# A change to a kernel

A Trainium2 kernel in raw Bass. Each change is traced through the code before it is run; then its result is given, and at the end why.

## The inputs

From the reference program:

~~~python
kernel_name = 'mk_early_fusion_d4_tok_img1024_r4_9e746f'
~~~

The reference program's inputs, by name, type and shape:

~~~text
x: float32 [16, 3, 96, 96]
txt: float32 [16, 77, 256]
L0_tok_W1: float32 [768, 256]
L0_tok_b1: float32 [256]
L0_tok_W2: float32 [256, 256]
L0_tok_b2: float32 [256]
L0_attn_W_dt: float32 [256, 256]
L0_attn_b_dt: float32 [256]
L0_attn_W_B: float32 [16, 256]
L0_attn_W_C: float32 [16, 256]
L0_attn_D_param: float32 [256]
L0_attn_A_log: float32 [256, 16]
L0_attn_gamma: float32 [256]
L0_attn_beta: float32 [256]
L0_ffn_gate_w: float32 [15, 256]
L0_ffn_fc1_w: float32 [15, 512, 256]
L0_ffn_fc1_b: float32 [15, 512]
L0_ffn_geglu_mult: float32 [15, 256]
L0_ffn_fc2_w: float32 [15, 256, 256]
L0_ffn_fc2_b: float32 [15, 256]
L0_ffn_s_fc1_w: float32 [1024, 256]
L0_ffn_s_fc1_b: float32 [1024]
L0_ffn_s_geglu_mult: float32 [512]
L0_ffn_s_fc2_w: float32 [256, 512]
L0_ffn_s_fc2_b: float32 [256]
L1_attn_W_f: float32 [768, 256]
L1_attn_b_f: float32 [768]
L1_attn_W_down: float32 [256, 384]
L1_ffn_W_fc: float32 [1024, 256]
L1_ffn_ln_w: float32 [1024]
L1_ffn_ln_b: float32 [1024]
L1_ffn_W_proj: float32 [256, 1024]
L2_attn_W_theta: float32 [64, 256]
L2_attn_W_phi: float32 [64, 256]
L2_attn_W_g: float32 [256, 256]
L2_ffn_w_gate: float32 [1024, 256]
L2_ffn_w_up: float32 [1024, 256]
L2_ffn_w_down: float32 [256, 1024]
L3_attn_params: float32 [16, 136]
L3_attn_Wv: float32 [256, 256]
L3_attn_bv: float32 [256]
L3_attn_Wo: float32 [256, 256]
L3_attn_bo: float32 [256]
L3_ffn_w_router: float32 [256, 8]
L3_ffn_w1: float32 [8, 256, 1024]
L3_ffn_b1: float32 [8, 1024]
L3_ffn_w2: float32 [8, 1024, 256]
L3_ffn_b2: float32 [8, 256]
~~~

## The kernel

This version passes the check below. Parts that the changes do not touch are left out, as marked.

~~~python
import numpy as np
import concourse.bass as bass
from concourse import mybir
from contextlib import ExitStack
F32 = mybir.dt.float32
F16 = mybir.dt.float16
I32 = mybir.dt.int32
U32 = mybir.dt.uint32
ALU = mybir.AluOpType
ACT = mybir.ActivationFunctionType
AX = mybir.AxisListType
NB = 16
L = 113
LP = 36
D = 256
KC = D // 128
GB = 4
NG = NB // GB
GT = GB * L
T = NB * L
WS = 64.0
ROWS = ((0, 112), (112, 1))
EPS = 1e-5
# ... lines 24 to 29 left out
class Chain:
    def __init__(self, eng, sem, base=0):
        self.eng, self.sem, self.base, self.n = eng, sem, base, 0
    def step(self, ins):
        ins.then_inc(self.sem, 1)
        self.n += 1
        self.eng.wait_ge(self.sem, self.base + self.n)
class Stage:
    available, resting = [], []
    def __init__(self, nc, name):
        self.nc, self.name, self.ctx, self.sems = nc, name, ExitStack(), []
    def __enter__(self):
        return self
    def sb(self, name, shape, dt=F32):
        return self.ctx.enter_context(self.nc.sbuf_tensor(f"{self.name}_{name}", shape, dt))
    def ps(self, name, shape, dt=F32):
        return self.ctx.enter_context(self.nc.psum_tensor(f"{self.name}_{name}", shape, dt))
    def sem(self, name):
        number = Stage.available.pop(0)
        self.sems.append(self.nc.alloc_semaphore(f"{self.name}_{name}", number))
        return self.sems[-1]
# ... lines 51 to 60 left out
def split_weights(st, core, loads, again=()):
# ... lines 62 to 66 left out
    hi_done = st.sem("weights_hi")
# ... lines 68 to 83 left out
    def __init__(self, nc):
        self.nc, self.ctx = nc, ExitStack()
    def sb(self, name, shape, dt=F32):
        return self.ctx.enter_context(self.nc.sbuf_tensor(name, shape, dt, side="right"))
# ... lines 88 to 90 left out
    def __init__(self, st, tag, loads):
        self.loads = loads
        self.buf = [st.sb(f"{tag}_{load[0]}_f32", list(load[1].shape)) for load in loads]
        self.landed = [st.sem(f"{tag}_{load[0]}_landed") for load in loads]
        self.hi_done = st.sem(f"{tag}_hi")
# ... lines 96 to 98 left out
    def high(self, act, n):
        act.wait_ge(self.landed[n], 16)
        act.activation(self.loads[n][2], self.buf[n][:], ACT.Copy, scale=WS).then_inc(self.hi_done, 1)
    def low(self, dve, n):
        dve.wait_ge(self.hi_done, n + 1)
        dve.scalar_tensor_tensor(self.loads[n][3], self.buf[n][:], WS, self.loads[n][2], ALU.mult, ALU.subtract)
# ... lines 105 to 130 left out
        dram, out, scale = self.mats[i]
# ... lines 132 to 138 left out
        cols = slice(h * n, (h + 1) * n)
# ... lines 140 to 153 left out
    FC = 4
    def __init__(self, early):
        FC = self.FC
        self.s1_hi, self.s1_lo = (early.sb(f"shared_{n}", [128, KC, 2 * FC * 128], F16) for n in ("s1_hi", "s1_lo"))
        self.s2_hi, self.s2_lo = (early.sb(f"shared_{n}", [128, FC, D], F16) for n in ("s2_hi", "s2_lo"))
        self.b1 = early.sb("shared_b1", [128, 2 * FC])
        self.b2_hi, self.b2_lo = early.sb("shared_b2_hi", [1, D], F16), early.sb("shared_b2_lo", [1, D], F16)
class GruWeights:
    EC = 3
    def __init__(self, early):
        EC = self.EC
        self.wf_hi, self.wf_lo = (early.sb(f"gru_{n}", [128, KC, 2 * EC * 128], F16) for n in ("wf_hi", "wf_lo"))
        self.wd_hi, self.wd_lo = (early.sb(f"gru_{n}", [128, EC, D], F16) for n in ("wd_hi", "wd_lo"))
        self.bf, self.nbf = early.sb("gru_bf", [128, 2 * EC]), early.sb("gru_nbf", [128, 2 * EC])
class GeluWeights:
    FC, HF = 8, 1024
    def __init__(self, early):
        self.wq, self.wp = early.sb("bg_wq", [128, KC, self.HF], F16), early.sb("bg_wp", [128, self.FC, D], F16)
        self.scales = early.sb("bg_scales", [128, 2])
        self.lnw, self.lnb = early.sb("bg_lnw", [128, self.FC]), early.sb("bg_lnb", [128, self.FC])
class LinearWeights:
    Z = 64
    def __init__(self, early):
        self.wt_hi, self.wt_lo = (early.sb(f"la_{n}", [128, KC, self.Z], F16) for n in ("wt_hi", "wt_lo"))
        self.wg_hi, self.wg_lo = (early.sb(f"la_{n}", [128, KC, self.Z + D], F16) for n in ("wg_hi", "wg_lo"))
class GluWeights:
    FC, HF = 8, 1024
    def __init__(self, early):
        self.wg, self.wu = (early.sb(f"glu_{n}", [128, KC, self.HF], F16) for n in ("wg", "wu"))
        self.wd = early.sb("glu_wd", [128, self.FC, D], F16)
        self.scales = early.sb("glu_scales", [128, 3])
# ... lines 185 to 198 left out
        self.d, self.w, self.g, FC = d, w, g, w.FC
# ... lines 200 to 204 left out
        self.bg = Ternary(st, "bg", [(d["w_fc"], flat(g.wq), g.scales[:, 0:1]), (d["w_proj"], flat(g.wp), g.scales[:, 1:2])],
                          lambda dve, out, tot, inv: dve.tensor_scalar(out, tot, inv, 1e-6, ALU.mult, ALU.add), 1)
# ... lines 207 to 263 left out
        self.d, self.gru = d, gru
# ... lines 265 to 286 left out
    def __init__(self, st, d, glu, mha):
        self.mha = mha
        self.glu = Ternary(st, "glu", [(d["w_gate"], flat(glu.wg), glu.scales[:, 0:1]),
                                       (d["w_up"], flat(glu.wu), glu.scales[:, 1:2]),
                                       (d["w_dn"], flat(glu.wd), glu.scales[:, 2:3])],
                           lambda dve, out, tot, inv: dve.tensor_scalar(out, tot, inv, 1e-5, ALU.mult, ALU.max), 3)
        self.row, self.heads = st.sb("row", [128, 1], I32), st.sb("heads", [128, mha.H], F16)
        self.numbered, self.masks, self.made = st.sem("numbered"), st.sem("row_masks"), st.sem("spread_made")
# ... lines 295 to 298 left out
        mha, MS = self.mha, 64.0
        pool.iota(self.row[:], pattern=[[0, 1]], base=0, channel_multiplier=1).then_inc(self.numbered, 1)
        self.glu.set_ones(pool)
        ch = Chain(pool, self.made)
        ch.step(pool.memset(self.heads[:], 0.0))
        for half in range(8):
# ... lines 305 to 312 left out
        mha = self.mha
# ... lines 314 to 359 left out
        b1 = st.sb("b1", [128, KC])
# ... lines 361 to 414 left out
                def step(at):
                    copy_tokens(at)
                    mw.low(dve, at)
# ... lines 418 to 444 left out
        six = st.sb("six", [L, NB, 6])
        s, dd, sd = st.sb("s", [L, NB]), st.sb("dd", [L, NB]), st.sb("sd", [L, NB])
        var = st.sb("var", [L, NB])
        counted, chain_sem = st.sem("counted"), st.sem("chain")
        var_ready, sd_ready = st.sem("var_ready"), st.sem("sd_ready")
# ... lines 450 to 466 left out
    me, m2e, mo, m2o = six[:, :, 1], six[:, :, 2], six[:, :, 4], six[:, :, 5]
# ... lines 468 to 473 left out
def stage_features(nc, core, name, src, affine=None, full=None, rows=None):
    with Stage(nc, name) as st:
        xr = [st.sb(f"xr{u}", [L, GB, D]) for u in range(2)]
        tp = [[st.ps(f"tp{u}{c}", [128, 512]) for c in range(KC)] for u in range(2)]
        normed, tp_ready, hi_done = st.sem("normed"), st.sem("tp_ready"), st.sem("hi_done")
# ... lines 479 to 485 left out
        with nc.Block() as block:
# ... lines 487 to 538 left out
            if rows is not None:
                @block.gpsimd
                def _(pool):
                    for i in range(NG // 2):
                        for u in range(2):
                            pool.wait_ge(row_hi, i * 2 + (u + 1))
                            pool.tensor_tensor(parts[u][:, :, 1, :], xr[u][:], parts[u][:, :, 0, :],
                                               ALU.subtract).then_inc(row_lo, 1)
                @block.sync
                def _(sp):
                    table = rows.rearrange("(g b t) n -> g t b n", b=GB, t=L)
                    with sp.Fori(0, NG // 2) as i:
                        for u in range(2):
                            sp.wait_ge(row_lo, i * 2 + (u + 1))
                            group = table[bass.ds(i * 2 + u, 1)].rearrange("a t b n -> (a t) b n")
                            split = parts[u][:].rearrange("p b a n -> p b (a n)").bitcast(F32)
                            for r, n in ROWS:
# ... lines 556 to 561 stand in the diff
        six = st.sb("six", [L, NB, 6])
        s, dd, sd, var = (st.sb(n, [L, NB]) for n in ("s", "dd", "sd", "var"))
        prod = [st.sb(f"prod{j}", [L, GB // 2, D]) for j in range(2)]
        landed, normed, counted = st.sem("skip_landed"), st.sem("normed"), st.sem("counted")
        chain_sem, pool_mul, pool_add = st.sem("chain"), st.sem("pool_mul"), st.sem("pool_add")
        var_ready, sd_ready = st.sem("var_ready"), st.sem("sd_ready")
        with nc.Block() as block:
# ... lines 569 to 572 left out
            def _(dve):
                for b in range(NB):
                    dve.tensor_scalar(core.xn[:, b, :], core.h[:, b, :], core.mean[:, b:b + 1], core.rstd[:, b:b + 1],
                                      ALU.subtract, ALU.mult).then_inc(normed, 1)
# ... lines 577 to 604 left out
def need(eng, sem, value):
    if not isinstance(value, int) or value > 0:
        eng.wait_ge(sem, value)
# ... lines 608 to 613 left out
        row, low = st.sb("row", [128, 1], I32), st.sb("low", [128, 1])
# ... lines 615 to 717 left out
    R = 4
    UN = KC * NS
    with Stage(nc, "scan") as st:
        bx, hs, ch = ([st.sb(f"{n}{r}", [128, GT]) for r in range(R)] for n in ("bx", "hs", "ch"))
        ct, yt = ([st.sb(f"{n}{r}", [128, GT]) for r in range(2)] for n in ("ct", "yt"))
        pb, py = ([st.ps(f"{n}{j}", [128, 512]) for j in range(2)] for n in ("pb", "py"))
# ... lines 724 to 763 left out
                def turn(q, c):
                    pe.wait_ge(y_out, q * KC + (c + 1))
                    need(pe, added, q * KC + c)
                    for j in range(GB):
                        last = pe.transpose(pt[0:L, j, :], yt[c][:, j * L:(j + 1) * L], core.ident[:])
                    last.then_inc(turned, 1)
# ... lines 770 to 840 left out
    def __init__(self, i, c, n=4):
        self.i, self.c, self.n, self.j = i, c, n, i * n + c
# ... lines 843 to 853 left out
class Moe:
    def __init__(self, name, experts, picks, in_chunks, hid_chunks, gelu, mult, norm):
        self.name, self.E, self.K, self.NF, self.FH = name, experts, picks, in_chunks, hid_chunks
        self.gelu, self.mult, self.norm = gelu, mult, norm
        self.blocks = (picks * T + 127 * experts) // 128
        self.blocks += 1 - self.blocks % 2
        self.words = -(-self.blocks // PACK)
        self.halves = 2 if KC * in_chunks * 128 > 1024 else 1
        self.steps = experts * self.halves
    def buffers(self, nc, ctx, weights):
        def sb(name, shape, dt, ctx=ctx):
            return ctx.enter_context(nc.sbuf_tensor(f"{self.name}_{name}", shape, dt))
        self.b1 = sb("b1", [128, self.E, self.NF], F32)
# ... lines 867 to 873 left out
        self.rows = nc.dram_tensor(f"{self.name}_rows", [T, D], F32, kind="Internal").ap()
# ... lines 875 to 888 left out
        self.landed, self.hi_done, self.lo_done = ([st.sem(f"w_{n}{p}") for p in range(depth)]
                                                   for n in ("landed", "hi", "lo"))
# ... lines 891 to 917 left out
    def high(self, act, at):
        b, uses = at.of(self.depth)
        act.wait_ge(self.landed[b], uses * 16 + 16)
        for dst, src, g in self.parts(at, self.w1h, self.w2h):
            ins = act.activation(dst, src.rearrange("p (a n) -> p a n", a=1), ACT.Copy if g is None
                                 else ACT.Identity, scale=WS if g is None else g)
        ins.then_inc(self.hi_done[b], 1)
# ... lines 925 to 982 left out
        chain_sem, places = st.sem("chain"), st.sem("places")
# ... lines 984 to 1156 left out
def stage_experts(nc, core, m, prepare=None):
    N, NF, FH = m.blocks, m.NF, m.FH
    with Stage(nc, m.name + "x") as st:
        two, three, four = range(2), range(3), range(4)
# ... lines 1161 to 1163 left out
        b1 = [st.sb(f"b1{p}", [128, 1, NF]) for p in two]
        gate = [st.sb(f"gate{p}", [128, FH, 128]) for p in two] if m.gelu else None
        act32 = [st.sb(f"a{p}", [128, FH, 128]) for p in two]
        a_hi, a_lo = ([st.sb(f"{n}{r}", [128, FH, 128], F16) for r in three] for n in ("ah", "al"))
# ... lines 1168 to 1170 left out
        py = [st.ps(f"py{p}", [128, 512]) for p in two]
        idx_ready, gathered, turned = ([st.sem(f"{n}{p}") for p in four] for n in ("idx_ready", "gathered", "turned"))
        xb_ready, h_ready, b1_ready, gate_ready, a_ready, hi_ready, lo_ready, y_ready, y_out, stored = (
            [st.sem(f"{n}{p}") for p in two] for n in (
                "xb_ready", "h_ready", "b1_ready", "gate_ready", "a_ready", "hi_ready", "lo_ready", "y_ready",
                "y_out", "stored"))
# ... lines 1177 to 1197 left out
                def step(at):
                    gather(at + 3)
                    bias(at)
# ... lines 1201 to 1323 left out
                def low(n):
                    p, r = n % 2, n % 3
                    dve.wait_ge(a_ready[p], n // 2 + 1)
                    dve.wait_ge(hi_ready[p], n // 2 + 1)
                    if n >= 3:
                        dve.wait_ge(y_ready[(n - 3) % 2], (n - 3) // 2 + 1)
                    dve.tensor_tensor(a_lo[r][:], act32[p][:], a_hi[r][:], ALU.subtract).then_inc(lo_ready[p], 1)
# ... lines 1331 to 1360 left out
class Combine:
    def __init__(self, st, m):
        self.m = m
# ... lines 1364 to 1372 stand in the diff
            for k in range(m.K):
                pool.indirect_dma_start(self.got[j][k][:], None, m.out[:, :],
                                        bass.IndirectOffsetOnAxis(ap=m.slot[:, b, k:k + 1], axis=0)
                                        ).then_inc(self.gathered[j], 16)
# ... lines 1377 to 1388 left out
def stage_combine(nc, core, m, out):
    with Stage(nc, m.name + "c") as st:
        combine = Combine(st, m)
        stored = st.sem("stored")
        rows = out.rearrange("b t d -> t b d")
        with nc.Block() as block:
            @block.sync
            def _(sp):
                for q in range(NG):
                    sp.wait_ge(combine.added, (q + 1) * GB)
# ... lines 1399 to 1406 left out
            def _(dve):
                for b in range(NB):
                    combine.add(dve, core, b // GB, b % GB)
def stage_shared(nc, core, d, m, w, middle):
    FC = w.FC
# ... lines 1412 to 1421 stand in the diff
            "x_ready", "g_ready", "gated", "a_ready", "hi_ready", "lo_ready"))
        o_ready, o_free = ([st.sem(f"{n}{p}") for p in two] for n in ("o_ready", "o_free"))
        combine = Combine(st, m)
        with nc.Block() as block:
            @block.sync
            def _(sp):
# ... lines 1428 to 1451 stand in the diff
                        tok = slice(j * L, (j + 1) * L)
                        for f in range(FC):
                            mm3(pe, po[p][:], a_hi[q % 2][:, f, tok], a_lo[q % 2][:, f, tok], s2_hi[:, f, :],
                                s2_lo[:, f, :], f == 0, False)
                        pe.matmul(po[p][:], core.ones16[0:1, 0:L], b2_hi[:], start=False, stop=False)
                        pe.matmul(po[p][:], core.ones16[0:1, 0:L], b2_lo[:], start=False,
                                  stop=True).then_inc(o_ready[p], 1)
# ... lines 1459 to 1466 stand in the diff
                    n = q * FC + f
                    act.wait_ge(a_ready, n + 1)
                    if f == 0 and q >= 2:
                        act.wait_ge(o_ready[0], (q - 1) * 2)
                        act.wait_ge(o_ready[1], (q - 1) * 2)
                    act.activation(a_hi[q % 2][:, f, :], a32[n % R][:], ACT.Copy).then_inc(hi_ready, 1)
                for q in range(NG):
                    for f in range(FC):
                        n = q * FC + f
# ... lines 1476 to 1487 stand in the diff
                    n = q * FC + f
                    dve.wait_ge(hi_ready, n + 1)
# ... lines 1490 to 1502 stand in the diff
                        dve.wait_ge(x_ready, n + 1)
# ... lines 1504 to 1518 stand in the diff
    with Stage(nc, "gru") as st:
# ... lines 1520 to 1525 stand in the diff
        pk, px = ([st.ps(f"{n}{p}", [128, 512]) for p in two] for n in ("pk", "px"))
        po = [st.ps(f"po{p}", [L, D]) for p in two]
        edges = st.sem("edges")
        k_ready, x_ready, sig_ready, sum_ready, drive_ready, scanned, hi_ready, lo_ready = (
            st.sem(n) for n in ("k_ready", "x_ready", "sig_ready", "sum_ready", "drive_ready", "scanned",
                                "hi_ready", "lo_ready"))
        o_ready, o_free = ([st.sem(f"{n}{p}") for p in two] for n in ("o_ready", "o_free"))
        N = NG * EC
        unit = lambda n: divmod(n, EC)
        groups = lambda t: t.rearrange("p (b t) -> p b t", t=L)
        with nc.Block() as block:
# ... lines 1537 to 1539 left out
            @block.gpsimd
            def _(pool):
# ... lines 1542 to 1548 stand in the diff
                    pe.wait_ge(lo_ready, q * EC + EC)
                    for j in tiles:
                        p2 = j % 2
                        need(pe, o_free[p2], q * 2 + j // 2)
                        for k in range(EC):
                            last = mm3(pe, po[p2][:], h_hi[q % 2][:, k, j, 1:LS], h_lo[q % 2][:, k, j, 1:LS],
                                       wd_hi[:, k, :], wd_lo[:, k, :], k == 0, k == EC - 1)
                        last.then_inc(o_ready[p2], 1)
                for n in range(N):
# ... lines 1558 to 1561 left out
                    for out, ee, sem in ((pk[p], e, k_ready), (px[p], EC + e, x_ready)):
                        for k in range(KC):
                            last = mm3(pe, out[:, 0:GT], wf_hi[:, k, ee * 128:(ee + 1) * 128],
                                       wf_lo[:, k, ee * 128:(ee + 1) * 128], core.xt_hi[:, k, cols],
                                       core.xt_lo[:, k, cols], k == 0, k == KC - 1)
# ... lines 1567 to 1574 stand in the diff
                def gates(n):
                    e, p = n % EC, n % 2
                    act.wait_ge(k_ready, n + 1)
                    need(act, scanned, n - 1)
                    act.activation(keep[p][:, :, 1:LS], groups(pk[p][:, 0:GT]), ACT.Sigmoid, bias=nbf[:, e:e + 1],
                                   scale=-1.0 / WS)
                    act.activation(zg[p][:], pk[p][:, 0:GT], ACT.Sigmoid, bias=bf[:, e:e + 1], scale=1.0 / WS)
                    act.wait_ge(x_ready, n + 1)
                    act.activation(sx[p][:], px[p][:, 0:GT], ACT.Sigmoid, bias=bf[:, EC + e:EC + e + 1],
                                   scale=1.0 / WS)
                    act.activation(rx[p][:], px[p][:, 0:GT], ACT.Relu, bias=bf[:, EC + e:EC + e + 1],
                                   scale=1.0 / WS).then_inc(sig_ready, 1)
                def round_state(n):
                    q, e = unit(n)
                    act.wait_ge(scanned, n + 1)
                    if e == 0:
                        need(act, o_ready[0], q * 2 - 2)
                        need(act, o_ready[1], q * 2 - 2)
                    act.activation(h_hi[q % 2][:, e, :, :], hs[n % 2][:], ACT.Copy).then_inc(hi_ready, 1)
                gates(0)
# ... lines 1595 to 1601 stand in the diff
                def scan(n):
                    p = n % 2
# ... lines 1604 to 1613 left out
                def split(n):
                    q, e = unit(n)
                    dve.wait_ge(hi_ready, n + 1)
                    dve.tensor_tensor(h_lo[q % 2][:, e, :, :], hs[n % 2][:], h_hi[q % 2][:, e, :, :],
                                      ALU.subtract).then_inc(lo_ready, 1)
                def add(q, tiles):
                    for j in tiles:
                        p2, b = j % 2, q * GB + j
# ... lines 1622 to 1627 stand in the diff
                    if q and e == 2:
# ... lines 1629 to 1643 stand in the diff
    with Stage(nc, "bgm") as st:
        two = range(2)
        g = [st.sb(f"g{p}", [L, HF]) for p in two]
        gn = [st.sb(f"gn{p}", [L, GB, HF]) for p in two]
        six, mv, rs = st.sb("six", [L, 2, 6]), st.sb("mv", [L, 2]), st.sb("rs", [L, 1])
        half = st.sb("half", [L, 1])
        full = [st.sb(f"full{p}", [128, GT]) for p in two]
# ... lines 1651 to 1666 stand in the diff
                        hidden(q, u, j)
# ... lines 1668 to 1683 stand in the diff
                    p = j % 2
                    need(pe, gelu_done, q * GB + (j - 1))
                    tok = bass.ds(q * GT + j * L, L)
# ... lines 1687 to 1694 left out
                def features(q, u, f):
                    if f == 0:
                        pe.wait_ge(normed, q * GB + GB)
                    need(pe, full_ready, q * FC + (f - 1))
                    for j in range(GB):
                        last = pe.transpose(pt[f % 2][:, j * L:(j + 1) * L], gn[u][:, j, f * 128:(f + 1) * 128],
# ... lines 1701 to 1716 stand in the diff
                    p = j % 2
                    act.wait_ge(h_ready, q * GB + (j + 1))
                    need(act, normed, q * GB + (j - 1))
# ... lines 1720 to 1734 stand in the diff
                    p, n = j % 2, q * GB + j
# ... lines 1736 to 1740 left out
                    dve.bn_stats(six[:, 1, :], g[p][:, 512:1024]).then_inc(stats, 1)
                    wait_alone(dve, core, stats, n + 1)
                    dve.bn_aggr(mv[:], six[:].rearrange("p a n -> p (a n)")).then_inc(aggr, 1)
                    dve.wait_ge(aggr, n + 1)
                    dve.tensor_scalar(mv[:, 1:2], mv[:, 1:2], EPS, None, ALU.add).then_inc(eps_added, 1)
                def normalize(q, u, j):
                    n = q * GB + j
                    dve.wait_ge(pow_ready, n + 1)
                    dve.tensor_scalar(gn[u][:, j, :], g[j % 2][:], mv[:, 0:1], rs[:],
                                      ALU.subtract, ALU.mult).then_inc(normed, 1)
                    dve.wait_ge(normed, n + 1)
                def features(q, u, f):
                    dve.wait_ge(hi_ready, q * FC + (f + 1))
# ... lines 1754 to 1763 stand in the diff
                        if 0 < q <= NG:
                            features(q - 1, 1 - q % 2, j * 2)
                        if q < NG:
# ... lines 1767 to 1774 stand in the diff
    with Stage(nc, "la") as st:
        wt_hi, wt_lo, wg_hi, wg_lo = w.wt_hi, w.wt_lo, w.wg_hi, w.wg_lo
        th_hi, th_lo = (st.sb(n, [Z, GT], F16) for n in ("th_hi", "th_lo"))
        two = range(2)
# ... lines 1779 to 1781 left out
        ppg, pm, po = ([st.ps(f"{n}{p}", [s, 512]) for p in two] for n, s in (("ppg", L), ("pm", Z), ("po", L)))
        th_ready, th_high, th_split = st.sem("th_ready"), st.sem("th_high"), st.sem("th_split")
        g_ready, g_high, g_split, m_ready, m_high, m_split, o_ready, o_free = (
            [st.sem(f"{n}{p}") for p in two] for n in (
                "g_ready", "g_high", "g_split", "m_ready", "m_high", "m_split", "o_ready", "o_free"))
# ... lines 1787 to 1843 left out
                def add(q, j):
                    p = j % 2
                    dve.wait_ge(o_ready[p], q * 2 + (j // 2 + 1))
                    b = bass.ds(q * GB + j, 1)
                    dve.tensor_tensor(core.h[:, b, :], po[p][:, 0:D].unsqueeze(1), core.h[:, b, :],
                                      ALU.add).then_inc(o_free[p], 1)
# ... lines 1850 to 1866 left out
    FC, HF = 8, 1024
# ... lines 1868 to 1877 left out
            normed, chain_sem, rounded, t_ready = (st.sem(n) for n in ("normed", "chain", "rounded", "t_ready"))
# ... lines 1879 to 1929 left out
            pg, pu = ([st.ps(f"{n}{p}", [L, 512]) for p in two] for n in ("pg", "pu"))
            pt = [st.ps(f"pt{p}", [128, FC, 128], F16) for p in two]
            po = [st.ps(f"po{p}", [L, D]) for p in two]
            g_ready, silu_done, gu_done = st.sem("g_ready"), st.sem("silu_done"), st.sem("gu_done")
            chain_sem, quant = st.sem("chain"), st.sem("quant")
# ... lines 1935 to 1965 left out
                    def step(at):
                        halves(at.j + 1)
                        turn(at)
                        down(at + -1)
# ... lines 1970 to 2026 left out
                    def add(at):
                        (p, before), b = at.of(2), bass.ds(at.j, 1)
                        dve.wait_ge(o_ready[p], before + 1)
                        dve.scalar_tensor_tensor(core.h[:, b, :], po[p][:].unsqueeze(1), dq[p][:], core.h[:, b, :],
                                                 ALU.mult, ALU.add).then_inc(o_free[p], 1)
# ... lines 2032 to 2038 left out
def stage_attention(nc, core, d, m, w):
    H, HD = 16, 16
    HG = 4
    MS = 64.0
# ... lines 2043 to 2046 left out
        two = range(2)
# ... lines 2048 to 2050 left out
        unit = st.sb("unit", [L, 2, 48], F16)
# ... lines 2052 to 2302 left out
                def add(j):
                    dve.wait_ge(out_ready, j + 1)
                    b = bass.ds(j, 1)
                    dve.scalar_tensor_tensor(core.h[:, b, :], pvo[:, 1, :].unsqueeze(1), 1.0 / WS, core.h[:, b, :],
                                             ALU.mult, ALU.add).then_inc(h_added, 1)
# ... lines 2308 to 2342 left out
        sb = lambda n, s, dt=F32: ctx.enter_context(nc.sbuf_tensor(f"ssm_{n}", s, dt))
# ... lines 2344 to 2355 left out
def program(nc, d, out):
    Stage.available, Stage.resting = list(nc.free_semaphores), []
    with ExitStack() as ctx:
        core = Core()
        def sb(name, shape, dt=F32):
            return ctx.enter_context(nc.sbuf_tensor(name, shape, dt))
        core.h = sb("h", [L, NB, D])
        core.xt_hi, core.xt_lo = sb("xt_hi", [128, KC, T], F16), sb("xt_lo", [128, KC, T], F16)
        core.ident, core.ident16 = sb("ident", [128, 128]), sb("ident16", [128, 128], F16)
        core.ones16, core.eps = sb("ones16", [128, 128], F16), sb("eps", [128, 1])
        core.mean, core.rstd = sb("mean", [L, NB]), sb("rstd", [L, NB])
        core.gate = nc.alloc_semaphore("gate", Stage.available.pop(0))
        stage_constants(nc, core)
        moe0, moe3 = Moe("m0", 15, 3, 4, 2, True, True, True), Moe("m3", 8, 1, 8, 8, False, False, False)
        with ExitStack() as first:
# ... lines 2371 to 2379 left out
            mha = AttentionWeights(w_mha)
            gru, gelu, linear = GruWeights(w_mid), GeluWeights(w_mid), LinearWeights(w_mid)
            shared = SharedWeights(w_shared)
            stage_experts(nc, core, moe0, lambda st: PrepareShared(st, d, shared, gelu))
            weights.close()
# ... lines 2385 to 2396 stand in the diff
        w_mid.free()
        with ExitStack() as last:
            moe3.buffers(nc, last, last)
            stage_norm_stats(nc, core, "mhas", core.h)
            stage_features(nc, core, "mhaf", core.h)
# ... lines 2402 to 2424 left out
    rows, cols = np.tril_indices(HD)
# ... lines 2426 to 2493 left out
~~~

## The check

Each version is built for the chip and then run in the instruction-level simulator with its race detector on. The run must end, and the outputs must be finite and agree with the reference within bounds. A version can fail by a data race, a semaphore race, a deadlock, NaN or inf, wrong values, a read of memory that it has not written, or a refusal by the build. The simulator fills memory that was never written with NaN and refuses most reads of bytes that still belong to an earlier tile.

## Change 1, to the kernel above

~~~diff
--- before.py
+++ after.py
@@ -556,6 +556,69 @@
                                 sp.dma_start(group[r:r + n], split[r:r + n]).then_inc(stored[u], 16)
                     for u in range(2):
                         sp.wait_ge(stored[u], 16 * len(ROWS) * (NG // 2))
+class NextFeatures:
+    def __init__(self, st, core, banks):
+        self.core, self.banks = core, banks
+        self.six = st.sb("nx_six", [L, NB, 6])
+        self.s, self.dd, self.var, self.nmean, self.rstd, self.shift, self.half = (
+            st.sb(f"nx_{n}", [L, NB]) for n in ("s", "dd", "var", "nmean", "rstd", "shift", "half"))
+        self.xr = [st.sb(f"nx_xr{u}", [L, GB, D]) for u in range(2)]
+        self.tp = [st.ps(f"nx_tp{u}", [128, 512]) for u in range(banks)]
+        self.half_set, self.counted, self.chain, self.var_ready, self.raised, self.rstd_ready = (
+            st.sem(f"nx_{n}") for n in ("half_set", "counted", "chain", "var_ready", "raised", "rstd_ready"))
+        self.normed, self.turned, self.hi_done, self.lo_done = (
+            st.sem(f"nx_{n}") for n in ("normed", "turned", "hi_done", "lo_done"))
+    def begin(self, pool):
+        pool.memset(self.half[:], -0.5).then_inc(self.half_set, 1)
+    def stats(self, dve, b):
+        dve.bn_stats(self.six[:, b, :], self.core.h[:, b, :]).then_inc(self.counted, 1)
+    def moments(self, dve, q):
+        g = slice(q * GB, (q + 1) * GB)
+        me, m2e, mo, m2o = (self.six[:, g, i] for i in (1, 2, 4, 5))
+        s, dd, var, nmean = (t[:, g] for t in (self.s, self.dd, self.var, self.nmean))
+        dve.wait_ge(self.counted, (q + 1) * GB)
+        ch = Chain(dve, self.chain, q * 4)
+        dve.tensor_tensor(s, me, mo, ALU.add)
+        ch.step(dve.tensor_tensor(dd, me, mo, ALU.subtract))
+        dve.tensor_scalar(nmean, s, -0.5, None, ALU.mult)
+        ch.step(dve.tensor_tensor(dd, dd, dd, ALU.mult))
+        ch.step(dve.scalar_tensor_tensor(var, dd, D / 4.0, m2e, ALU.mult, ALU.add))
+        ch.step(dve.tensor_tensor(var, var, m2o, ALU.add))
+        dve.tensor_scalar(var, var, 1.0 / D, EPS, ALU.mult, ALU.add).then_inc(self.var_ready, 1)
+    def scale(self, pool, q):
+        g = slice(q * GB, (q + 1) * GB)
+        if q == 0:
+            pool.wait_ge(self.half_set, 1)
+        pool.wait_ge(self.var_ready, q + 1)
+        pool.tensor_tensor(self.rstd[:, g], self.var[:, g], self.half[:, g], ALU.pow).then_inc(self.raised, 1)
+        pool.wait_ge(self.raised, q + 1)
+        pool.tensor_tensor(self.shift[:, g], self.nmean[:, g], self.rstd[:, g], ALU.mult).then_inc(self.rstd_ready, 1)
+    def normalise(self, act, q):
+        act.wait_ge(self.rstd_ready, q + 1)
+        need(act, self.turned, (q - 1) * KC)
+        for j in range(GB):
+            b = q * GB + j
+            act.activation(self.xr[q % 2][:, j, :], self.core.h[:, b, :], ACT.Identity, bias=self.shift[:, b:b + 1],
+                           scale=self.rstd[:, b:b + 1]).then_inc(self.normed, 1)
+    def turn(self, pe, q, c):
+        n = q * KC + c
+        pe.wait_ge(self.normed, (q + 1) * GB)
+        need(pe, self.lo_done, n + 1 - self.banks)
+        for j in range(GB):
+            last = pe.transpose(self.tp[n % self.banks][:, j * L:(j + 1) * L], self.xr[q % 2][:, j, c * 128:(c + 1) * 128],
+                                self.core.ident[0:L, 0:L])
+        last.then_inc(self.turned, 1)
+    def high(self, act, q, c):
+        n = q * KC + c
+        act.wait_ge(self.turned, n + 1)
+        act.activation(self.core.xt_hi[:, c, q * GT:(q + 1) * GT], self.tp[n % self.banks][:, 0:GT],
+                       ACT.Copy).then_inc(self.hi_done, 1)
+    def low(self, dve, q, c):
+        n = q * KC + c
+        cols = slice(q * GT, (q + 1) * GT)
+        dve.wait_ge(self.hi_done, n + 1)
+        dve.tensor_tensor(self.core.xt_lo[:, c, cols], self.tp[n % self.banks][:, 0:GT], self.core.xt_hi[:, c, cols],
+                          ALU.subtract).then_inc(self.lo_done, 1)
 def stage_norm_twice(nc, core, d_row):
     with Stage(nc, "twice") as st:
         skip = st.sb("skip", [L, D])
@@ -1364,9 +1427,9 @@
         self.got = [[st.sb(f"got{j}{k}", [128, D]) for k in range(m.K)] for j in range(GB)]
         self.gathered = [st.sem(f"gathered{j}") for j in range(GB)]
         self.added, self.picks_added = st.sem("added"), st.sem("picks_added")
-    def gather(self, pool, core):
+    def gather(self, pool, core, batches=range(NB)):
         m = self.m
-        for b in range(NB):
+        for b in batches:
             j = b % GB
             if b >= GB:
                 wait_alone(pool, core, self.added, b - GB + 1)
@@ -1412,10 +1475,11 @@
     with Stage(nc, "shared") as st:
         s1_hi, s1_lo, s2_hi, s2_lo, b1, b2_hi, b2_lo = w.s1_hi, w.s1_lo, w.s2_hi, w.s2_lo, w.b1, w.b2_hi, w.b2_lo
         middle = middle(st)
-        two, R = range(2), 3
+        two, R, RP = range(2), 3, 2
+        nx = NextFeatures(st, core, 2)
         gate, a32 = ([st.sb(f"{n}{r}", [128, GT]) for r in range(R)] for n in ("gate", "a32"))
         a_hi, a_lo = ([st.sb(f"{n}{p}", [128, FC, GT], F16) for p in two] for n in ("a_hi", "a_lo"))
-        px, pg = ([st.ps(f"{n}{r}", [128, 512]) for r in range(R)] for n in ("px", "pg"))
+        px, pg = ([st.ps(f"{n}{r}", [128, 512]) for r in range(RP)] for n in ("px", "pg"))
         po = [st.ps(f"po{p}", [L, D]) for p in two]
         assert FC == GB
         x_ready, g_ready, gated, a_ready, hi_ready, lo_ready = (st.sem(n) for n in (
@@ -1428,24 +1492,28 @@
                 middle.on_sync(sp)
             @block.gpsimd
             def _(pool):
-                combine.gather(pool, core)
+                nx.begin(pool)
+                combine.gather(pool, core, range(3 * GB))
+                nx.scale(pool, 0)
+                combine.gather(pool, core, range(3 * GB, NB))
+                for q in range(1, NG):
+                    nx.scale(pool, q)
             @block.tensor
             def _(pe):
                 def features(q):
                     cols = slice(q * GT, (q + 1) * GT)
                     for f in range(FC):
                         n = q * FC + f
-                        if n >= R:
-                            pe.wait_ge(a_ready, n - R + 1)
-                        for out, ff, sem in ((pg[n % R], FC + f, g_ready), (px[n % R], f, x_ready)):
+                        need(pe, a_ready, n - RP + 1)
+                        for out, ff, sem in ((pg[n % RP], FC + f, g_ready), (px[n % RP], f, x_ready)):
                             for k in range(KC):
                                 last = mm3(pe, out[:, 0:GT], s1_hi[:, k, ff * 128:(ff + 1) * 128],
                                            s1_lo[:, k, ff * 128:(ff + 1) * 128], core.xt_hi[:, k, cols],
                                            core.xt_lo[:, k, cols], k == 0, k == KC - 1)
                             last.then_inc(sem, 1)
-                def outputs(q):
+                def outputs(q, tiles=range(GB)):
                     pe.wait_ge(lo_ready, q * FC + FC)
-                    for j in range(GB):
+                    for j in tiles:
                         p = j % 2
                         if q or j >= 2:
                             pe.wait_ge(o_free[p], q * 2 + j // 2)
@@ -1459,8 +1527,16 @@
                 features(0)
                 for q in range(1, NG):
                     features(q)
+                    if q >= 2:
+                        for c in range(KC):
+                            nx.turn(pe, q - 2, c)
                     outputs(q - 1)
-                outputs(NG - 1)
+                outputs(NG - 1, (0, 1))
+                for c in range(KC):
+                    nx.turn(pe, NG - 2, c)
+                outputs(NG - 1, (2, 3))
+                for c in range(KC):
+                    nx.turn(pe, NG - 1, c)
             @block.scalar
             def _(act):
                 def high(q, f):
@@ -1476,12 +1552,21 @@
                         act.wait_ge(g_ready, n + 1)
                         if n >= R:
                             act.wait_ge(a_ready, n - R + 1)
-                        act.activation(gate[n % R][:], pg[n % R][:, 0:GT], ACT.Gelu, bias=b1[:, FC + f:FC + f + 1],
+                        act.activation(gate[n % R][:], pg[n % RP][:, 0:GT], ACT.Gelu, bias=b1[:, FC + f:FC + f + 1],
                                        scale=1.0 / WS).then_inc(gated, 1)
                         if f:
                             high(q, f - 1)
                         middle.on_scalar(act, n)
+                        if q >= 2 and f == 2:
+                            nx.normalise(act, q - 2)
                     high(q, FC - 1)
+                    if q >= 2:
+                        for c in range(KC):
+                            nx.high(act, q - 2, c)
+                for q in (NG - 2, NG - 1):
+                    nx.normalise(act, q)
+                    for c in range(KC):
+                        nx.high(act, q, c)
             @block.vector
             def _(dve):
                 def low(q, f):
@@ -1490,13 +1575,18 @@
                     dve.tensor_tensor(a_lo[q % 2][:, f, :], a32[n % R][:], a_hi[q % 2][:, f, :],
                                       ALU.subtract).then_inc(lo_ready, 1)
                     combine.add(dve, core, q, f)
-                def add(q):
-                    for j in range(GB):
+                def add(q, tiles=range(GB)):
+                    for j in tiles:
                         p, b = j % 2, q * GB + j
                         dve.wait_ge(combine.added, b + 1)
                         dve.wait_ge(o_ready[p], q * 2 + (j // 2 + 1))
                         dve.scalar_tensor_tensor(core.h[:, b, :], po[p][:], 1.0 / (WS * WS), core.h[:, b, :],
                                                  ALU.mult, ALU.add).then_inc(o_free[p], 1)
+                def measure(q):
+                    for j in range(GB):
+                        dve.wait_ge(o_free[j % 2], q * 2 + j // 2 + 1)
+                        nx.stats(dve, q * GB + j)
+                    nx.moments(dve, q)
                 for q in range(NG):
                     for f in range(FC):
                         n = q * FC + f
@@ -1504,15 +1594,26 @@
                         dve.wait_ge(gated, n + 1)
                         if n >= R:
                             dve.wait_ge(lo_ready, n - R + 1)
-                        dve.scalar_tensor_tensor(a32[n % R][:], px[n % R][:, 0:GT], b1[:, f:f + 1], gate[n % R][:],
+                        dve.scalar_tensor_tensor(a32[n % R][:], px[n % RP][:, 0:GT], b1[:, f:f + 1], gate[n % R][:],
                                                  ALU.add, ALU.mult).then_inc(a_ready, 1)
                         if f:
                             low(q, f - 1)
                         middle.on_vector(dve, n)
                     low(q, FC - 1)
+                    if q >= 2:
+                        for c in range(KC):
+                            nx.low(dve, q - 2, c)
                     if q:
                         add(q - 1)
-                add(NG - 1)
+                        measure(q - 1)
+                for j in range(GB):
+                    add(NG - 1, (j,))
+                    if j == 1:
+                        for c in range(KC):
+                            nx.low(dve, NG - 2, c)
+                measure(NG - 1)
+                for c in range(KC):
+                    nx.low(dve, NG - 1, c)
 def stage_gru(nc, core, d, w, late):
     EC = w.EC
     LS = L + 1
@@ -1520,6 +1621,7 @@
         wf_hi, wf_lo, wd_hi, wd_lo, bf, nbf = w.wf_hi, w.wf_lo, w.wd_hi, w.wd_lo, w.bf, w.nbf
         late = late(st)
         two = range(2)
+        nx = NextFeatures(st, core, 1)
         keep, drive, hs = ([st.sb(f"{n}{p}", [128, GB, LS]) for p in two] for n in ("keep", "drive", "hs"))
         zg, sx, rx = ([st.sb(f"{n}{p}", [128, GT]) for p in two] for n in ("zg", "sx", "rx"))
         h_hi, h_lo = ([st.sb(f"{n}{p}", [128, EC, GB, LS], F16) for p in two] for n in ("h_hi", "h_lo"))
@@ -1542,7 +1644,10 @@
                 for p in two:
                     pool.memset(keep[p][:, :, 0:1], 0.0).then_inc(edges, 1)
                     pool.memset(drive[p][:, :, 0:1], 0.5).then_inc(edges, 1)
+                nx.begin(pool)
                 late.on_pool(pool)
+                for q in range(NG):
+                    nx.scale(pool, q)
             @block.tensor
             def _(pe):
                 def outputs(q, tiles):
@@ -1567,8 +1672,15 @@
                         last.then_inc(sem, 1)
                     if q and e:
                         outputs(q - 1, (0, 1) if e == 1 else (2, 3))
+                    if q >= 2 and e:
+                        nx.turn(pe, q - 2, e - 1)
                     late.on_tensor(pe, n)
-                outputs(NG - 1, (0, 1, 2, 3))
+                outputs(NG - 1, (0, 1))
+                for c in range(KC):
+                    nx.turn(pe, NG - 2, c)
+                outputs(NG - 1, (2, 3))
+                for c in range(KC):
+                    nx.turn(pe, NG - 1, c)
             @block.scalar
             def _(act):
                 act.wait_ge(edges, 4)
@@ -1595,7 +1707,19 @@
                 for n in range(1, N):
                     gates(n)
                     round_state(n - 1)
+                    q, e = unit(n)
+                    if q >= 2 and e == 0:
+                        nx.normalise(act, q - 2)
+                    if q >= 2 and e == 2:
+                        nx.high(act, q - 2, 0)
+                    if q >= 3 and e == 0:
+                        nx.high(act, q - 3, 1)
                 round_state(N - 1)
+                nx.high(act, NG - 3, 1)
+                for q in (NG - 2, NG - 1):
+                    nx.normalise(act, q)
+                    for c in range(KC):
+                        nx.high(act, q, c)
             @block.vector
             def _(dve):
                 dve.wait_ge(edges, 4)
@@ -1622,6 +1746,11 @@
                         dve.wait_ge(o_ready[p2], q * 2 + (j // 2 + 1))
                         dve.scalar_tensor_tensor(core.h[:, b, :], po[p2][:], 1.0 / WS, core.h[:, b, :],
                                                  ALU.mult, ALU.add).then_inc(o_free[p2], 1)
+                def measure(q):
+                    for j in range(GB):
+                        dve.wait_ge(o_free[j % 2], q * 2 + j // 2 + 1)
+                        nx.stats(dve, q * GB + j)
+                    nx.moments(dve, q)
                 for n in range(N):
                     q, e = unit(n)
                     p = n % 2
@@ -1629,15 +1758,28 @@
                         add(q - 1, (0, 1))
                     if q >= 2 and e == 0:
                         add(q - 2, (2, 3))
+                        measure(q - 2)
                     dve.wait_ge(sig_ready, n + 1)
                     dve.scalar_tensor_tensor(rx[p][:], sx[p][:], 0.5, rx[p][:], ALU.min, ALU.add).then_inc(sum_ready, 1)
                     scan(n)
                     if n:
                         split(n - 1)
+                    if q >= 2 and e == 2:
+                        nx.low(dve, q - 2, 0)
+                    if q >= 3 and e == 0:
+                        nx.low(dve, q - 3, 1)
                     late.on_vector(dve, n)
                 split(N - 1)
+                nx.low(dve, NG - 3, 1)
                 add(NG - 2, (2, 3))
-                add(NG - 1, (0, 1, 2, 3))
+                measure(NG - 2)
+                add(NG - 1, (0, 1))
+                for c in range(KC):
+                    nx.low(dve, NG - 2, c)
+                add(NG - 1, (2, 3))
+                measure(NG - 1)
+                for c in range(KC):
+                    nx.low(dve, NG - 1, c)
 def stage_bit_gelu(nc, core, d, w):
     FC, HF = 8, 1024
     wq, wp, lnw, lnb = w.wq, w.wp, w.lnw, w.lnb
@@ -1651,16 +1793,17 @@
         a_hi, a_lo = ([st.sb(f"{n}{p}", [128, FC, GT], F16) for p in two] for n in ("a_hi", "a_lo"))
         ph = [st.ps(f"ph{p}", [L, HF]) for p in two]
         pt = [st.ps(f"pt{p}", [128, 512]) for p in two]
-        po = [st.ps(f"po{p}", [L, D]) for p in two]
+        po = st.ps("po", [L, D])
+        nx = NextFeatures(st, core, 1)
         pow_ready, half_made = st.sem("pow_ready"), st.sem("half_made")
         h_ready, gelu_done, stats, aggr, normed = (st.sem(n) for n in (
             "h_ready", "gelu_done", "stats", "aggr", "normed"))
         eps_added = st.sem("eps_added")
         t_ready, hi_ready, full_ready, lo_ready = (st.sem(n) for n in (
             "t_ready", "hi_ready", "full_ready", "lo_ready"))
-        o_ready, o_free = ([st.sem(f"{n}{p}") for p in two] for n in ("o_ready", "o_free"))
-        def pipeline(hidden, features, outputs):
-            for q in range(NG + 2):
+        o_ready, o_free = st.sem("o_ready"), st.sem("o_free")
+        def pipeline(hidden, features, outputs, following):
+            for q in range(NG + 3):
                 u = q % 2
                 for j in range(GB):
                     if q < NG:
@@ -1668,16 +1811,23 @@
                     if 0 < q <= NG:
                         for f in range(j * FC // GB, (j + 1) * FC // GB):
                             features(q - 1, 1 - u, f)
-                    if q >= 2:
+                    if 2 <= q < NG + 2:
                         outputs(q - 2, u, j)
+                    if q >= 3:
+                        following(q - 3, j)
         with nc.Block() as block:
             @block.gpsimd
             def _(pool):
                 pool.memset(half[:], -0.5).then_inc(half_made, 1)
+                nx.begin(pool)
                 pool.wait_ge(half_made, 1)
-                with pool.Fori(0, NB) as b:
+                for b in range(NB):
                     pool.wait_ge(eps_added, b + 1)
                     pool.tensor_tensor(rs[:], mv[:, 1:2], half[:], ALU.pow).then_inc(pow_ready, 1)
+                    if b == NB - GB:
+                        nx.scale(pool, 0)
+                for q in range(1, NG):
+                    nx.scale(pool, q)
             @block.tensor
             def _(pe):
                 def hidden(q, u, j):
@@ -1701,16 +1851,17 @@
                                             core.ident[0:L, 0:L])
                     last.then_inc(t_ready, 1)
                 def outputs(q, u, j):
-                    p = j % 2
                     pe.wait_ge(lo_ready, q * FC + FC)
-                    need(pe, o_free[p], q * 2 + j // 2)
+                    need(pe, o_free, q * GB + j)
                     tok = slice(j * L, (j + 1) * L)
                     for f in range(FC):
-                        pe.matmul(po[p][:], a_hi[u][:, f, tok], wp[:, f, :], start=f == 0, stop=False)
-                        last = pe.matmul(po[p][:], a_lo[u][:, f, tok], wp[:, f, :], start=False,
-                                         stop=f == FC - 1)
-                    last.then_inc(o_ready[p], 1)
-                pipeline(hidden, features, outputs)
+                        pe.matmul(po[:], a_hi[u][:, f, tok], wp[:, f, :], start=f == 0, stop=False)
+                        last = pe.matmul(po[:], a_lo[u][:, f, tok], wp[:, f, :], start=False, stop=f == FC - 1)
+                    last.then_inc(o_ready, 1)
+                def following(q, j):
+                    if j >= 2:
+                        nx.turn(pe, q, j - 2)
+                pipeline(hidden, features, outputs, following)
             @block.scalar
             def _(act):
                 def hidden(q, u, j):
@@ -1720,15 +1871,19 @@
                     act.activation(g[p][:], ph[p][:], ACT.Gelu).then_inc(gelu_done, 1)
                 def features(q, u, f):
                     if f == 0:
-                        need(act, o_ready[0], q * 2 - 2)
-                        need(act, o_ready[1], q * 2 - 2)
+                        need(act, o_ready, (q - 1) * GB)
                     act.wait_ge(t_ready, q * FC + (f + 1))
                     need(act, lo_ready, q * FC + (f - 1))
                     act.activation(full[f % 2][:], pt[f % 2][:, 0:GT], ACT.Identity, bias=lnb[:, f:f + 1],
                                    scale=lnw[:, f:f + 1]).then_inc(full_ready, 1)
                     act.wait_ge(full_ready, q * FC + (f + 1))
                     act.activation(a_hi[u][:, f, :], full[f % 2][:], ACT.Copy).then_inc(hi_ready, 1)
-                pipeline(hidden, features, lambda q, u, j: None)
+                def following(q, j):
+                    if j == 1:
+                        nx.normalise(act, q)
+                    if j >= 2:
+                        nx.high(act, q, j - 2)
+                pipeline(hidden, features, lambda q, u, j: None, following)
             @block.vector
             def _(dve):
                 def hidden(q, u, j):
@@ -1754,10 +1909,18 @@
                     dve.tensor_tensor(a_lo[u][:, f, :], full[f % 2][:], a_hi[u][:, f, :],
                                       ALU.subtract).then_inc(lo_ready, 1)
                 def outputs(q, u, j):
-                    p, b = j % 2, q * GB + j
-                    dve.wait_ge(o_ready[p], q * 2 + (j // 2 + 1))
-                    dve.tensor_tensor(core.h[:, b, :], po[p][:], core.h[:, b, :], ALU.add).then_inc(o_free[p], 1)
-                for q in range(NG + 2):
+                    b = q * GB + j
+                    dve.wait_ge(o_ready, b + 1)
+                    dve.tensor_tensor(core.h[:, b, :], po[:], core.h[:, b, :], ALU.add).then_inc(o_free, 1)
+                def following(q, j):
+                    if j == 0:
+                        dve.wait_ge(o_free, (q + 1) * GB)
+                        for i in range(GB):
+                            nx.stats(dve, q * GB + i)
+                        nx.moments(dve, q)
+                    if j >= 2:
+                        nx.low(dve, q, j - 2)
+                for q in range(NG + 3):
                     for j in range(GB):
                         if q < NG:
                             hidden(q, q % 2, j)
@@ -1767,8 +1930,10 @@
                             normalize(q, q % 2, j)
                         if 0 < q <= NG:
                             features(q - 1, 1 - q % 2, j * 2 + 1)
-                        if q >= 2:
+                        if 2 <= q < NG + 2:
                             outputs(q - 2, q % 2, j)
+                        if q >= 3:
+                            following(q - 3, j)
 def stage_linear_attention(nc, core, d, w):
     Z = 64
     W2 = Z + D
@@ -2385,12 +2550,9 @@
             stage_shared(nc, core, d, moe0, shared, lambda st: PrepareMiddle(st, d, gru, linear, mha))
         w_shared.free()
         glu = GluWeights(w_glu)
-        for tag, stage in (("gru", lambda: stage_gru(nc, core, d, gru, lambda st: PrepareLate(st, d, glu, mha))),
-                           ("bg", lambda: stage_bit_gelu(nc, core, d, gelu)),
-                           ("la", lambda: stage_linear_attention(nc, core, d, linear))):
-            stage_norm_stats(nc, core, tag + "s", core.h)
-            stage_features(nc, core, tag + "f", core.h)
-            stage()
+        stage_gru(nc, core, d, gru, lambda st: PrepareLate(st, d, glu, mha))
+        stage_bit_gelu(nc, core, d, gelu)
+        stage_linear_attention(nc, core, d, linear)
         stage_norm_stats(nc, core, "glus", core.h)
         stage_bit_glu(nc, core, d, glu)
         w_glu.free()
~~~

### Trace

1. Hunks in diff order.
 - `NextFeatures` is new: SBUF `six`, seven [L,NB] tiles and two `xr`; `banks` PSUM tiles `tp`; ten semaphores.
 - `Combine.gather` takes `batches`.
 - `stage_shared`: `px`/`pg` go from 3 to 2 banks each, `tp` has 2, the pool gather is split, and turn/normalise/high/low/measure are inserted.
 - `stage_gru`: `tp` has 1 bank, with the same insertions by `q, e`.
 - `stage_bit_gelu`: one `po`, single `o_ready`/`o_free`, pipeline to NG+3, pool `Fori` unrolled, `following` added.
 - `program`: the norm and feature stages before gru, bg and la go.

2. Banks. Shared: px 2 + pg 2 + po 2 + tp 2 = 8, where it was 3+3+2 = 8. Bgm: `ph` [L,1024] F32 is 2 banks each, 4; pt 2; po 1; tp 1; total 8, as before. Gru: pk 2 + px 2 + po 2 + tp 1 = 7, leaving one for `late(st)`, whose allocations are left out. Whether 1 KiB tiles get whole banks is not printed; the old `po0`/`po1` are written by PE and read by DVE at the same time in passing code, which fits separate banks.

3. SBUF. One nx set is 384 + 448 + 8192 = 9024 bytes per partition. The full totals cannot be formed. The printed bgm buffers are g 8K, gn 32K, full 3.6K, a 28.9K, beside h 16K and xt 14.5K, far from 208 KiB.

4. Arithmetic of `moments`. M2 total = m2e + m2o + D/4·dd², and var = that/D + EPS. `nmean` = -s/2, `shift` = nmean·rstd, so Identity gives (h-mean)·rstd. `Chain` has four steps per group and base q*4: waits 1..4, 5..8, and so on. Does `nmean` read `s` too early? `s` is followed by the dd subtract, whose completion is waited for; VectorE is strict FIFO, so `s` is finished. `nmean` reaches the pool through `var_ready`, raised by a later DVE instruction. Operands are legal: `six[:, g, i]` is [L,4], the bn_stats input is 256 wide, pool operands are all SBUF, and `pow` on pool already appears for `rs`.

5. Reuse inside `NextFeatures`. `turn` n waits `lo_done >= n+1-banks`, so the tile's last DVE reader is finished, and that reader itself waited for `hi_done`. With one bank, n=1 waits for 1; with two, n=2 waits for 1. `xr[q%2]` is rewritten after `turned >= (q-1)*KC`, so q=2 waits for 2, both transposes of group 0.

6. Does `high` overwrite xt columns still read by the stage's own matmuls? In shared, `features(q-2)` precedes `turn(q-2, c)` on PE. MATMULs complete in program order, and ACT waits `turned`, so the reads are over. `low` follows `hi_done`. Gru and bg have the same order: the matmuls of group q-2 (q-3) stand ahead of its turn.

7. Shared, pool order. Gather b=11 needs `added >= 8`, batch 7, combined by DVE in `low(1,3)`. Then `scale(0)` needs `measure(0)`, at DVE's end of q=1. `add(0)` needs PE `outputs(0)`, after `features(1)`, with no turn ahead of it. Gathers 12..15 need added 9..12, met during q=2, whose batches 8..11 are already gathered. `scale(1)` needs `measure(1)` at the end of q=2. No cycle.

8. Shared, q=2. PE features n=11 waits a_ready 10, which is f=1. ACT reaches f=2 and `normalise(0)` with rstd_ready 1 available. PE turns n=0,1 wait normed 4. ACT then does `high(0,c)`, DVE `low(0,c)`, then `add(1)`; PE has `outputs(1)` after the turns. At q=3 turn n=2 wants lo_done 1, already 2. With RP=2, rewriting `pg[n%2]` waits a_ready n-1, which implies gated n-1, so both readers are done; n=0,1 skip.

9. Shared tail. PE: outputs(3; 0,1), turns n=4,5 (lo_done 3,4, met in q=3), outputs(3; 2,3), turns n=6,7. ACT: normalise(2), highs, normalise(3). DVE: add j=0,1, `low(2,c)`, add j=2,3, `measure(3)`, lows. `scale(2)` rests on `measure(2)`, reached in q=3 because PE issues outputs(2) there. It drains.

10. Gru, first use. DVE n=6: `add(0,(2,3))` with o_ready from PE n=5, then `measure(0)`. ACT n=6: `normalise(0)`. PE n=7: outputs(1;0,1), turn 0. PE n=8: outputs(1;2,3) wants o_free 3, given by add(1,(0,1)) at the start of DVE n=8. Turn 1 wants lo_done 1: DVE n=8 needs sig_ready 9 (PE matmul n=8 is earlier in PE order), split(7), then hi_done 1 from ACT n=8, which needs only turned 1. Closed.

11. Gru, last trips. n=9: normalise(1), then high(0,1), with DVE low(0,1). n=10 turn n=2 wants lo_done 2; n=11 turn n=3 wants 3, from low(1,0). After the loop high(1,1)/low(1,1) bring 4. PE turns 4 and 5 want 4 and 5; DVE adds (3; 0,1) before low(2,0), and PE issued those outputs first. It drains.

12. Gru pool: `late.on_pool` now stands before `scale(0)`, while ACT stops in n=6 for it. Does it wait for something DVE does after n=6? The start is iota, `set_ones`, memset and chained work; the rest is left out and stays an open risk.

13. Bg. Pool at b=12: pow first, then `scale(0)`. DVE q=3,j=0 runs normalize(3,0), which needs pow_ready 13, already issued, then outputs(1,0) and `following(0,0)` with o_free >= 4 from q=2. Then pool resumes b=13. ACT normalises at j=1; PE turns at j=2,3. Turn c=1 at j=3 wants lo_done 1, from DVE j=2, whose outputs wait was fed by PE j=2. Single `po`: PE waits `o_free >= q*GB+j`, DVE waits o_ready b+1. `a_hi` reuse: `(q-1)*GB` covers group q-2 entirely. Trip q=6 runs only `following(3,j)`.

14. Removed stages wrote `core.mean`/`core.rstd`; `stage_norm_stats` for glus and mhas still runs before their printed users. Xt for gru, bg and la now comes whole, 4 groups by 2 chunks, from the preceding stage. Semaphore recycling in `Stage` is left out; at most ten more per stage is modest.

15. No fault follows from the printed lines. The riskiest new access is ACT and DVE overwriting xt in place; `act.wait_ge(self.turned, n + 1)` closes it. What remains is unseen: PSUM and pool waits in `PrepareLate`. The forecast is that the version should pass.

Verdict before the run: it passes the check (chance of passing: 83 in 100).

### Result

The version passed the check. It also gave the right result on a Trainium2 chip.

## Why change 1 passed

A near version deadlocked:

~~~text
DeadlockException: Deadlock detected!
simulate(): machine quiescent with 25 timeline(s) still parked — deadlock:
  core 0 I-11466: parked on SemWait { wait: SyncWait { sync_type: semaphore, id: 147, ant_name: Some("shared_added"), wait_mode: sem_ge_imm, wait_value: Some(11), wait_reg: None }, receive_overhead_ns: 8 }
  core 0 I-11718: parked on SemWait { wait: SyncWait { sync_type: semaphore, id: 129, ant_name: Some("shared_nx_normed"), wait_mode: sem_ge_imm, wait_value: Some(4), wait_reg: None }, receive_overhead_ns: 29 }
[cut]
~~~

From that version to this one:

~~~diff
--- before.py
+++ after.py
@@ -578,5 +578,5 @@
         s, dd, var, nmean = (t[:, g] for t in (self.s, self.dd, self.var, self.nmean))
         dve.wait_ge(self.counted, (q + 1) * GB)
-        ch = Chain(dve, self.chain, q * 5)
+        ch = Chain(dve, self.chain, q * 4)
         dve.tensor_tensor(s, me, mo, ALU.add)
         ch.step(dve.tensor_tensor(dd, me, mo, ALU.subtract))
@@ -1428,7 +1428,7 @@
         self.gathered = [st.sem(f"gathered{j}") for j in range(GB)]
         self.added, self.picks_added = st.sem("added"), st.sem("picks_added")
-    def gather(self, pool, core):
+    def gather(self, pool, core, batches=range(NB)):
         m = self.m
-        for b in range(NB):
+        for b in batches:
             j = b % GB
             if b >= GB:
@@ -1494,6 +1494,8 @@
             def _(pool):
                 nx.begin(pool)
-                combine.gather(pool, core)
-                for q in range(NG):
+                combine.gather(pool, core, range(3 * GB))
+                nx.scale(pool, 0)
+                combine.gather(pool, core, range(3 * GB, NB))
+                for q in range(1, NG):
                     nx.scale(pool, q)
             @block.tensor
~~~

The riskiest spot is the Pool queue in `stage_shared`. ScalarE runs `nx.normalise(act, 0)` at q=2, f=2, which waits for `rstd_ready` 1, given only by `nx.scale(pool, 0)`. The split `combine.gather(pool, core, range(3 * GB))` puts that scale behind gather b=11, which needs `added` 8, reached in q=1.

The near version gathered all 16 batches first. Gather b=14 needs `added` 11, given by `low(2, 2)`, which VectorE reaches only after `gated` 12. ScalarE was stopped before that gate, so `added` stayed at 10. The message fits: `shared_added` parked at 11 (likely Pool) and `shared_nx_normed` at 4, which is `turn(0, 0)` on the PE. The cycle is Pool, VectorE, ScalarE, Pool.

The near version had a second fault, not reached in that run. `moments` makes four `ch.step` calls, so with `q * 5` the first step of group 1 brings the semaphore to 5 and waits for 6. The base `q * 4` makes it wait for 5.

The deciding rule comes from the code: each queue stops at its wait, so the increment it needs must not stand behind work that itself needs that queue's later increments.

The trace in hindsight. The forecast was right. Step 7 decided it: gather b=11 needs only `added` 8, then `scale(0)`, then gathers 12 to 15 with `added` 9 to 12. Step 8 added that ScalarE reaches f=2 with `rstd_ready` 1 available, and step 4 counted four chain steps per group against base `q*4`. Step 2 rested on a guess about whole banks for 1 KiB tiles, and step 12 on the left-out body of `late.on_pool`; the pass settles that the allocation fits and that the gru pool order does not deadlock.

To carry over. When work for a following stage is inserted into queues that already feed each other, find for each new wait the increment that meets it and what its queue must finish first, and count the chain steps per call against the base.
